# A change to a kernel

A Trainium2 kernel in raw Bass. Each change is traced through the code before it is run; then its result is given, and at the end why.

## The inputs

From the reference program:

~~~python
kernel_name = 'mk_prb_d1_jaxref_r8_73d949'
_drawn_inputs = setup_inputs
def setup_inputs(seed: int=0):
    np.random.seed(seed)
    _w = jnp.asarray
    def _L0_attn_setup():
        import jax, jax.numpy as jnp
        import numpy as np
        from math import sqrt
        ROPE_BASE = 6000.0
        def _rope_tables(seq_len, rope_dim, dtype):
            inv_freq = 1.0 / ROPE_BASE ** (jnp.arange(0, rope_dim, 2, dtype=jnp.float32) / rope_dim)
            t = jnp.arange(seq_len, dtype=jnp.float32)
            freqs = jnp.outer(t, inv_freq)
            emb = jnp.concatenate([freqs, freqs], axis=-1)
            return (jnp.cos(emb).astype(dtype), jnp.sin(emb).astype(dtype))
        def _rotate_half(x):
            x1, x2 = jnp.split(x, 2, axis=-1)
            return jnp.concatenate([-x2, x1], axis=-1)
        key = jax.random.key(seed)
        k1, k2, k3 = jax.random.split(key, 3)
        B, S, D = (2, 256, 128)
        H, DK = (16, 64)
        x = jax.random.normal(k1, (B, S, D), dtype=jnp.float32)
        W_qkv = jax.random.normal(k2, (3, H, DK, D), dtype=jnp.float32) * 0.02
        W_o = jax.random.normal(k3, (D, H * DK), dtype=jnp.float32) * 0.02
        return {'x': x, 'W_qkv': W_qkv, 'W_o': W_o}
    _L0_attn_in = _L0_attn_setup()
    def _L0_ffn_setup():
        import jax, jax.numpy as jnp
        import numpy as np
        TOP_K = 2
        key = jax.random.key(seed)
        ks = jax.random.split(key, 5)
        B, T, D, F, E = (2, 256, 128, 512, 8)
        x = jax.random.normal(ks[0], (B, T, D), dtype=jnp.float32)
        router_w = jax.random.normal(ks[1], (D, E + 1), dtype=jnp.float32) * 0.02
        router_b = jax.random.normal(ks[2], (E + 1,), dtype=jnp.float32) * 0.02
        w1 = jax.random.normal(ks[3], (E, D, F), dtype=jnp.float32) * 0.02
        w2 = jax.random.normal(ks[4], (E, F, D), dtype=jnp.float32) * 0.02
        return {'x': x, 'router_w': router_w, 'router_b': router_b, 'w1': w1, 'w2': w2}
    _L0_ffn_in = _L0_ffn_setup()
    _d = {'L0_attn_x': _L0_attn_in['x'], 'L0_attn_W_qkv': _L0_attn_in['W_qkv'], 'L0_attn_W_o': _L0_attn_in['W_o'], 'L0_ffn_router_w': _L0_ffn_in['router_w'], 'L0_ffn_router_b': _L0_ffn_in['router_b'], 'L0_ffn_w1': _L0_ffn_in['w1'], 'L0_ffn_w2': _L0_ffn_in['w2']}
    _x0 = _d['L0_attn_x']
    _d['L0_attn_x'] = jax.random.normal(jax.random.fold_in(jax.random.key(seed), 1), (32, 256, 128), dtype=_x0.dtype)
    del _x0
    return _d
def setup_inputs(seed=0):
    import zlib
    import numpy as np
    out = dict(_drawn_inputs(seed))
    spreads = {}
    factors = {'L0_ffn_router_b': 4.64,
     'L0_ffn_w1': 5.693,
     'L0_ffn_w2': 5.602,
     'L0_attn_W_qkv': 2.808,
     'L0_attn_W_o': 2.831}
    for name, (base, spread) in spreads.items():
        noise = np.random.default_rng([zlib.crc32(name.encode()), seed]).standard_normal(out[name].shape)
        drawn = base * np.exp(spread * noise) if base else spread * noise
        out[name] = jnp.asarray(drawn.astype(out[name].dtype))
    for name, factor in factors.items():
        out[name] = (out[name] * factor).astype(out[name].dtype)
    return out
~~~

## The kernel

This version passes the check below. Parts that the changes do not touch are left out, as marked.

~~~python
from contextlib import ExitStack
import concourse.bass as bass
from concourse import mybir
F32 = mybir.dt.float32
F16 = mybir.dt.float16
I16 = mybir.dt.int16
I32 = mybir.dt.int32
ALU = mybir.AluOpType
ACT = mybir.ActivationFunctionType
AX = mybir.AxisListType
P = 128
B, SEQ, D = 32, 256, 128
H, DK = 16, 64
ROPE = DK // 2
E, F = 8, 512
NT = B * SEQ // P
TPS = SEQ // P
GRP = 4
NG = H // GRP
FB = F // P
TOP = 2
MID = B // 2
PER = NT // MID
EARLY = 4
ET = 2 * P
MAX_T = NT * P // ET
TILES = TOP * NT * P // ET + E
SPARE = P
ROWS = SPARE + TILES * ET
BODY = 4
BITS = E.bit_length() - 1
BACKS = 4
LC = 16
NL = NT // LC
LQ = LC // 4
W_SCALE = 64.0
UNSCALE = 1.0 / W_SCALE
EPS = 1e-5
MASKED = 3.0e38
PW = P + 2 * P
PROLOGUE = [("rest", 0), ("rest", 1), ("rope", 0), ("rope", 1), ("rest", 2), ("rest", 3), ("rope", 2), ("rope", 3),
            ("v_low", 0), ("v_low", 1)]
PAIRS = H // 2
OPENERS = ((0, "rope", 0), (0, "rest", 0), (1, "rope", 1), (1, "rest", 1), (2, "v_high", 0), (2, "rest", 2),
           (3, "rope", 2), (3, "v_high", 1), (4, "rope", 3), (4, "rest", 3))
USUAL = ((0, "rope", 1), (0, "rest", 2), (1, "rope", 2), (1, "rest", 3), (2, "rope", 3), (2, "v_high", 0),
         (4, "v_high", 1))
AHEAD = ((5, "rest", 0), (6, "rope", 0), (7, "rest", 1))
OUTPUT_OF = {0: (5, 1), 1: (3, 2)}
LAST_OUTPUT = 6
VALUES = ((6, "v_low", 0), (7, "v_low", 1))
PJ_BANKS = 2
ROPES = 4
STACKED = 16
LO_HI = ((1, 0), (0, 1), (0, 0))
MIX_AT = 3
EARLY_AT = ((), (0, 1), (2, 3), (), (), (), (), ())
T_LAG, PV_LAG, OUT_LAG, INV_LAG, SPLIT_LAG, BACK_LAG = 1, 2, 2, 3, 4, 2
DVE_TURNED = (2, 4, 6, 8)
QUAD = 4
OUTPUTS = 3
SUMS = 2 * QUAD
OPENING, FORMER, TURN, REOPEN, LATTER, FINAL = range(6)
FILLS = (OPENING, REOPEN)
# ... lines 65 to 77 left out
UNITS = [(None, None, kind, j, 0) for kind, j in PROLOGUE]
# ... lines 79 to 84 left out
def sent_into(tile, n):
    return n if tile >= PER else 0
def attention_and_experts(nc, x, wqk, wvo, rw, rb, experts, tables, sorted_x, sorted_y, out):
    with ExitStack() as ctx:
        def sb(name, shape, dt):
            return ctx.enter_context(nc.sbuf_tensor(name, shape, dt))
        def sem(name):
            return ctx.enter_context(nc.semaphore(name))
# ... lines 93 to 111 left out
        ident = sb("ident", [P, P], F32)
# ... lines 113 to 119 left out
        def view(at, words, dt=F32):
            v = arena[:, at:at + words]
            return v if dt == F32 else v.bitcast(dt)
        STACK0, V, ROT, W, STACK1, PART, OT0, OT1, TURNED, ROPED, MASKS = (
            n * 1024 for n in (0, 4, 6, 7, 11, 15, 19, 21, 23, 24, 25))
# ... lines 125 to 133 left out
        names, at = {}, STACK1 + 3712
# ... lines 135 to 147 left out
        v_sb = view(V, 2048).rearrange("p (t n) -> p t n", t=TPS)
# ... lines 149 to 151 left out
        by_cos, by_sin = (view(TURNED + i * 512, 512).rearrange("p (c t) -> p c t", c=2) for i in range(2))
        roped = [view(ROPED + i * 512, 512).rearrange("p (c t) -> p c t", c=2) for i in range(2)]
        probs = sb("probs", [P, 4, PW], F32)
        masked = view(MASKS, 4 * PW).rearrange("p (i n) -> p i n", i=4)
        probsT = sb("probsT", [P, 4, PW], F32)
        half, variance, squares, skip = (probsT[:, 0, i * NT:(i + 1) * NT] for i in range(4))
        neg_max = sb("neg_max", [P, 4, TPS], F32)
        total = sb("total", [P, SUMS, TPS], F32)
        inv_total = sb("inv_total", [P, SUMS, TPS], F32)
        inv_parts = sb("inv_parts", [P, 2, SUMS, TPS], F16)
        ident_h = sb("ident_h", [P, P], F16)
        o_whole = sb("o_whole", [P, OUTPUTS, SEQ], F32)
        rot_q, rot_k = (view(ROT + i * 512, 2 * SEQ).rearrange("p (f t) -> p f t", f=2) for i in range(2))
        causal = sb("causal", [P, 2 * P], F32)
        raw_e = [view((OT0 if e < EARLY else PART) + e % EARLY * 2 * F, 2 * F) for e in range(E)]
        w_all = view(W, E * 2 * F, F16).rearrange("p (e l k f) -> p e l k f", e=E, l=2, k=2)
# ... lines 168 to 175 left out
        ys = [stage[:, 2 * i:2 * i + 2, :] for i in range(2)]
        bank = [ctx.enter_context(nc.psum_tensor(f"bank{i}", [P, 512], F32)) for i in range(8)]
        PJ, SC, TP = bank[0:2], bank[2:4], bank[4:6]
        PV = [b[:, 0:SEQ] for b in bank[6:8]]
        INV = [b[:, SEQ:2 * SEQ] for b in bank[6:8]]
        LG = bank[6:8]
        XB, HB, YB = bank[0:2], bank[2:6], bank[6:8]
        x_in = [sem(f"x_in{i}") for i in range(NL)]
# ... lines 184 to 186 left out
        zeroed, made = sem("zeroed"), sem("made")
# ... lines 188 to 200 left out
        k_stacked = [sem(f"k_stacked{r}") for r in range(GRP)]
        s_ready, s_masked, exp_done, inv_done, t_ready, pv_done = (sem(n) for n in (
            "s_ready", "s_masked", "exp_done", "inv_done", "t_ready", "pv_done"))
        inv_hi, inv_ready, inv_turned = (sem(n) for n in ("inv_hi", "inv_ready", "inv_turned"))
        t_out = [sem("t_out_dve"), sem("t_out_act")]
        o_out, o_scaled, o_hi, o_done = sem("o_out"), sem("o_scaled"), sem("o_hi"), sem("o_done")
        y_done = sem("y_done")
        xs_in = [sem(f"xs_in{i}") for i in range(BODY)]
        xs_ready, xs_high, xs_done = (sem(n) for n in ("xs_ready", "xs_high", "xs_done"))
# ... lines 210 to 212 left out
        gathered = [sem(f"gathered{i}") for i in range(BACKS)]
        combined, stored = sem("combined"), sem("stored")
        block = ctx.enter_context(nc.Block())
        MADE = 6
        ZEROED = 3 + E + 1 + 3
        sorted_x2 = nc.dram_tensor("sorted_x2_dram", (ROWS, D), F32, kind="Internal").ap()
        x_tiles = x.rearrange("b (t p) d -> p (b t) d", p=P)
# ... lines 220 to 224 left out
        WQK = [(4 * unit + c, head_rows(unit, c)) for unit in range(4) for c in range(4)]
        def by_head(w):
            return w.rearrange("p (r g n) -> p r g n", r=GRP, g=2)
        def evicted(b, s):
            before = sum(1 for turned in DVE_TURNED if turned <= s)
            return (t_out[0], 4 * b + before) if s in DVE_TURNED else (t_out[1], 12 * b + s + 1 - before)
        def past(b, p, lag):
            return (b, p - lag) if p >= lag else None if b in (0, MID) else (b - 1, p - lag + PAIRS)
        def former_samples(body):
            body(0, 0, OPENING)
            for b in range(1, MID - 1):
                body(b, b % 2, FORMER)
            body(MID - 1, 1, TURN)
# ... lines 238 to 241 left out
            body(B - 1, 1, FINAL)
        def units_at(b, p):
            return [(kind, j, of, u, PJ[u % PJ_BANKS]) for u, (at, period, kind, j, of) in enumerate(UNITS) if (at, period) == (b, p)]
        def due(b, p, lag):
            then = past(b, p, lag)
            return units_at(*then) if then else []
        def parts(kind, j):
# ... lines 249 to 255 left out
        def bank_free(u):
            _, _, kind, j, of = UNITS[u - PJ_BANKS]
            return read_out(kind, j, of)
        @block.sync
        def _(sp):
# ... lines 261 to 274 left out
            def load_expert(e):
                sp.dma_start(raw_e[e], experts[:, e * 2 * F:(e + 1) * 2 * F]).then_inc(raw_in[e], 16)
# ... lines 277 to 279 left out
            def stack_q(n, parity):
                sp.wait_ge(rest_lo, 4 * n + 2)
                sp.wait_ge(q_rope_lo, 2 * n + 2)
                for r in range(GRP):
                    stack(q_part, q_stack[parity], q_stacked, r)
            def stack_k(n, parity):
                sp.wait_ge(rest_lo, 4 * n + 4)
                sp.wait_ge(k_rope_lo, 2 * n + 2)
                for r in range(GRP):
                    stack(k_part, k_stack[parity], k_stacked, r)
            stack_q(0, 0)
            stack_k(0, 0)
            sp.wait_ge(split, 3)
            for e in range(EARLY):
                load_expert(e)
            clear(sorted_x2, cleared_second)
            def sample(b, parity, at):
                if at == OPENING:
                    sp.wait_ge(owned, 1)
                if at != FINAL:
                    stack_q(b + 1, 1 - parity)
                    stack_k(b + 1, 1 - parity)
                if at == TURN:
                    for r in range(GRP):
                        sp.wait_ge(q_stacked[r], STACKED * (b + 2))
                        sp.wait_ge(k_stacked[r], STACKED * (b + 2))
                    for e in range(EARLY, E):
                        load_expert(e)
                if at in (REOPEN, LATTER, FINAL):
                    store_former(b)
                if b >= MID + 2:
                    store_own(b - 2)
            def store_former(b):
                u = b - MID
                sp.wait_ge(combined, TOP * PER * u + TOP * TPS)
                tiles_at = slice(TPS * u, TPS * u + TPS) if isinstance(u, int) else bass.ds(TPS * u, TPS)
                sp.dma_start(out_tiles[:, tiles_at, :], acc[:, tiles_at, :]).then_inc(stored, 16)
            def store_own(b):
                sp.wait_ge(y_done, TPS * b + TPS)
                tiles_at = slice(TPS * b, TPS * b + TPS) if isinstance(b, int) else bass.ds(TPS * b, TPS)
                sp.dma_start(out_tiles[:, tiles_at, :], acc[:, tiles_at, :]).then_inc(stored, 16)
            former_samples(sample)
            def load(i, k):
                at = SPARE + i * ET
                for rows, to in ((sorted_x, xs), (sorted_x2, xs_second)):
                    tile = rows[at:at + ET, :] if isinstance(i, int) else rows[bass.ds(at, ET), :]
                    sp.dma_start(to[k], tile.rearrange("(k p) d -> p k d", p=P)).then_inc(xs_in[k], 16)
            for n in range(TOP):
                sp.wait_ge(sent[n], 16 * sends_until(n, NT, 0))
            sp.wait_ge(exp_done, H * MID)
            sp.wait_ge(y_done, TPS * (MID - 1))
            for i in range(BODY):
                load(i, i)
            def body(n, last):
                for k in range(BODY):
                    i = BODY * n + k
                    if not last:
                        sp.wait_ge(xs_ready, i + 1)
                        load(i + BODY, k)
                    sp.wait_ge(y2_done, i + 1)
                    at = SPARE + i * ET
                    rows = sorted_y[at:at + ET, :] if isinstance(i, int) else sorted_y[bass.ds(at, ET), :]
                    sp.dma_start(rows.rearrange("(k p) d -> p k d", p=P), ys[k % 2]).then_inc(ys_out[k % 2], 16)
            with sp.Fori(0, TILES // BODY - 1) as n:
                body(n, False)
# ... lines 345 to 350 left out
        def _(pool):
# ... lines 352 to 359 left out
            nc.gpsimd.memset(causal[:], 0.0).then_inc(zeroed, 1)
            nc.gpsimd.memset(half, -0.5).then_inc(zeroed, 1)
            for e in range(E + 1):
                nc.gpsimd.memset(rank[:, e:e + 1], float(E + 1 - e)).then_inc(zeroed, 1)
            nc.gpsimd.memset(below, 1.0).then_inc(zeroed, 1)
            nc.gpsimd.memset(ones, 1.0).then_inc(zeroed, 1)
            nc.gpsimd.memset(zero_rows, 0.0).then_inc(zeroed, 1)
            pool.wait_ge(zeroed, ZEROED)
            nc.gpsimd.affine_select(out=ident[:], in_=ident[:], compare_op=ALU.not_equal, fill=1.0, base=0,
                                    pattern=[[-1, P]], channel_multiplier=1).then_inc(made, 1)
            nc.gpsimd.affine_select(out=causal[:, P:2 * P], in_=causal[:, P:2 * P], compare_op=ALU.is_ge,
                                    fill=MASKED, base=0, pattern=[[-1, P]], channel_multiplier=1).then_inc(made, 1)
            nc.gpsimd.affine_select(out=below, in_=below, compare_op=ALU.is_gt, fill=0.0, base=0,
                                    pattern=[[1, P]], channel_multiplier=-1).then_inc(made, 1)
            nc.gpsimd.iota(lane_i[:], pattern=[[0, 1]], base=0, channel_multiplier=1).then_inc(made, 1)
            nc.gpsimd.iota(grid_i, pattern=[[1, TILES]], base=0, channel_multiplier=0).then_inc(made, 1)
            pool.wait_ge(made, MADE - 1)
            nc.gpsimd.tensor_copy(ident_h[:], ident[:]).then_inc(made, 1)
            for i in range(NL):
                ts = slice(i * LC, (i + 1) * LC)
                pool.wait_ge(var_done, i + 1)
                nc.gpsimd.tensor_tensor(rstd[:, ts], variance[:, ts], half[:, ts], ALU.pow).then_inc(rstd_done, 1)
            def rope_add(j, m):
                if j >= 2:
                    pool.wait_ge(q_rope_lo, 2 * m + j - 1)
                elif not (isinstance(m, int) and m == 0):
                    pool.wait_ge(k_rope_lo, 2 * m + j - 1)
                pool.wait_ge(turn_done, ROPES * m + j + 1)
                r = roped[j % 2]
                nc.gpsimd.tensor_tensor(r[:, 0, :], by_cos[:, 0, :], by_sin[:, 1, :], ALU.subtract)
                nc.gpsimd.tensor_tensor(r[:, 1, :], by_cos[:, 1, :], by_sin[:, 0, :], ALU.add).then_inc(rope_sum, 1)
            for j in range(ROPES):
                rope_add(j, 0)
# ... lines 393 to 450 left out
            def sample(b, parity, at):
                for p in range(PAIRS):
                    then = past(b, p, SPLIT_LAG)
                    if then:
                        o_split(8 * then[0] + then[1], then[1], then[0] % 2)
                    for kind, j, of, u, psum in due(b, p, 2):
                        if kind == "rope" and j < 2:
                            q_rope_low(j, of)
                    if b < MID:
                        if p % TOP == 0:
                            normalise_row(b, p // TOP)
                        send(b, p)
                    else:
                        gather(b, p)
                    for kind, j, of, u, psum in units_at(b, p):
                        if kind == "rope":
                            rope_add(j, of)
                    if p == MIX_AT:
                        if b >= MID:
                            mix(b)
                        elif b > 0:
                            mix(b - 1)
            def rest_of(b):
                if b == MID - 1:
                    mix(b)
                for p in range(PAIRS - SPLIT_LAG, PAIRS):
                    o_split(8 * b + p, p, b % 2)
# ... lines 478 to 486 left out
        def _(act):
# ... lines 488 to 533 left out
            for n, (kind, j) in enumerate(PROLOGUE):
# ... lines 535 to 540 left out
                if n == 1:
                    act.wait_ge(logits_done, 1)
                    nc.scalar.activation(prob, logit, ACT.Exp).then_inc(exp_logits, 1)
            def split_high(e):
                act.wait_ge(raw_in[e], 16)
                nc.scalar.activation(w_hi[:, e, :, :], raw_e[e].rearrange("p (k f) -> p k f", k=2),
                                     ACT.Copy, scale=W_SCALE).then_inc(raw_hi, 1)
            for e in range(EARLY):
                split_high(e)
            def t_evict(G, s):
                act.wait_ge(t_ready, G + 1)
                if not (isinstance(G, int) and G < 4):
                    act.wait_ge(pv_done, G - 3)
                nc.scalar.activation(probsT[:, s % 4, :], TP[s % 2][:, 0:PW], ACT.Copy).then_inc(t_out[1], 1)
            def o_copy(J, j):
                act.wait_ge(inv_turned, J + 1)
                if J >= OUTPUTS:
                    act.wait_ge(o_done, J - OUTPUTS + 1)
                nc.scalar.activation(o_whole[:, J % OUTPUTS, :], PV[j % 2], ACT.Copy).then_inc(o_out, 1)
            def exps(b, s, at_first):
                G = 16 * b + s
                act.wait_ge(s_masked, G + 1)
                if not (at_first and s < 4):
                    act.wait_ge(t_ready, G - 3)
                if not (at_first and s < SUMS) and s % QUAD == 0:
                    act.wait_ge(inv_done, G // QUAD - 1)
                for t, (at, w) in enumerate(((0, P), (P, 2 * P))):
                    last = nc.scalar.activation(probs[:, s % 4, at:at + w], masked[:, s % 4, at:at + w], ACT.Exp,
                                                bias=neg_max[:, s % 4, t:t + 1], scale=-1.0,
                                                accum_out=total[:, s % SUMS, t:t + 1])
                last.then_inc(exp_done, 1)
            def sample(b, parity, at):
                for p in range(PAIRS):
                    turned(past(b, p, OUT_LAG))
                    then = past(b, p, INV_LAG)
                    if then:
                        o_copy(8 * then[0] + then[1], then[1])
                    for s in (2 * p, 2 * p + 1):
                        exps(b, s, at == OPENING)
                    for kind, j, of, u, psum in units_at(b, p):
                        if kind == "rest":
                            rest_high(j, u, psum, of, True)
                        elif kind in ("v_low", "v_high"):
                            v_copy(kind, j, u, psum, 16 * of - 8 if kind == "v_low" else None if at == OPENING else 16 * of)
                    for kind, j, of, u, psum in due(b, p, 1):
                        if kind == "rope":
                            rope_high(j, of)
            def turned(then):
                if then:
                    for s in (2 * then[1], 2 * then[1] + 1):
                        if s not in DVE_TURNED:
                            t_evict(16 * then[0] + s, s % 4)
            def rest_of(b, at):
                turned((b, 6))
                o_copy(8 * b + 5, 5)
                turned((b, 7))
                o_copy(8 * b + 6, 6)
                if at == TURN:
                    split_high(EARLY)
                o_copy(8 * b + 7, 7)
                if at == TURN:
                    for e in range(EARLY + 1, E):
                        split_high(e)
            former_samples(sample)
            rest_of(MID - 1, TURN)
            nc.scalar.activation(warm[:], rstd[:, 0:1], ACT.Gelu)
            def xs_part(i, k):
                act.wait_ge(xs_ready, i + 1)
                if not (isinstance(i, int) and i < 2):
                    act.wait_ge(h_ready, 2 * i - 2)
                nc.scalar.activation(xs_hi[k % 2], XB[k % 2][:, 0:ET], ACT.Copy).then_inc(xs_high, 1)
            def output(i, k, first):
                act.wait_ge(y2_ready, i + 1)
                if not first:
                    act.wait_ge(ys_out[k % 2], 16 * (i // 2) if isinstance(i, int) else 8 * (i - k % 2))
                nc.scalar.activation(ys[k % 2].rearrange("p k d -> p (k d)"), YB[k % 2][:, 0:ET], ACT.Copy).then_inc(y2_done, 1)
            def body(n, first, last):
                for k in range(BODY):
                    i = BODY * n + k
                    if not (last and k == BODY - 1):
                        xs_part(i + 1, k + 1)
                    for j in range(2):
                        act.wait_ge(h_ready, 2 * i + j + 1)
                        if not (first and k < 2):
                            act.wait_ge(h_lo, 2 * i + j - 3)
                        nc.scalar.activation(hid[k % 2 * 2 + j], HB[k % 2 * 2 + j][:], ACT.Gelu, scale=UNSCALE).then_inc(h_gelu, 1)
                    act.wait_ge(h_gelu, 2 * i + 2)
                    if not (first and k < 2):
                        act.wait_ge(y2_ready, i - 1)
                    nc.scalar.activation(hid_hi[k % 2][:, 2:4, :].rearrange("p f t -> p (f t)"), hid[k % 2 * 2 + 1],
                                         ACT.Copy).then_inc(h_hi_act, 1)
                    if not (first and k == 0):
                        output(i - 1, (k - 1) % BODY, first and k <= 2)
# ... lines 634 to 643 left out
        def _(dve):
# ... lines 645 to 823 left out
            router_mix()
            def masks(b, s):
                dve.wait_ge(s_ready, 8 * b + s // 2 + 1)
                if not (b == 0 and s < 4):
                    dve.wait_ge(exp_done, 16 * b + s - 2)
                for i in range(2):
                    for t, (at, w) in enumerate(((0, P), (P, 2 * P))):
                        last = nc.vector.tensor_tensor_reduce(
                            out=masked[:, (s + i) % 4, at:at + w], in0=SC[i][:, at:at + w], in1=causal[:, 2 * P - w:2 * P],
                            scale=1.0, scalar=MASKED, op0=ALU.add, op1=ALU.min, accum_out=neg_max[:, (s + i) % 4, t:t + 1])
                    last.then_inc(s_masked, 1)
            def invert(N, n):
                dve.wait_ge(exp_done, QUAD * N + QUAD)
                of = slice(n % 2 * QUAD, n % 2 * QUAD + QUAD)
                inv, hi, lo = inv_total[:, of, :], inv_parts[:, 0, of, :], inv_parts[:, 1, of, :]
                nc.vector.reciprocal(inv, total[:, of, :]).then_inc(inv_done, 1)
                if N >= 2:
                    dve.wait_ge(inv_turned, 2 * N - 2)
                dve.wait_ge(inv_done, N + 1)
                nc.vector.scalar_tensor_tensor(hi, inv, W_SCALE, inv, ALU.mult, ALU.max).then_inc(inv_hi, 1)
                dve.wait_ge(inv_hi, N + 1)
                nc.vector.scalar_tensor_tensor(lo, inv, W_SCALE, hi, ALU.mult, ALU.subtract).then_inc(inv_ready, 1)
            def t_evict(G, s):
                dve.wait_ge(t_ready, G + 1)
                if not (isinstance(G, int) and G < 4):
                    dve.wait_ge(pv_done, G - 3)
                nc.vector.tensor_copy(probsT[:, s % 4, :], TP[s % 2][:, 0:PW]).then_inc(t_out[0], 1)
            def o_scale(J, j):
                dve.wait_ge(o_out, J + 1)
                dve.wait_ge(inv_turned, J + 1)
                whole = o_whole[:, J % OUTPUTS, :]
                nc.vector.scalar_tensor_tensor(whole, INV[j % 2], UNSCALE, whole, ALU.mult, ALU.mult).then_inc(o_scaled, 1)
            def y_add(b, t, u, psum, former):
                if former:
                    dve.wait_ge(mixed, b + 1)
                else:
                    dve.wait_ge(combined, TOP * PER * (b - MID) + TOP * PER)
                dve.wait_ge(pj_ready, u + 1)
                a = row(acc, b * TPS + t)
                nc.vector.scalar_tensor_tensor(a, psum[:, 0:D], UNSCALE, a, ALU.mult, ALU.add).then_inc(y_done, 1)
            def split_low(e):
                low(w_lo[:, e, :, :].rearrange("p k f -> p (k f)"), raw_e[e],
                    w_hi[:, e, :, :].rearrange("p k f -> p (k f)"), 4 + e).then_inc(split, 1)
            def turned(then):
                if then:
                    for s in (2 * then[1], 2 * then[1] + 1):
                        if s in DVE_TURNED:
                            t_evict(16 * then[0] + s, s % 4)
            def sample(b, parity, at):
                for p in range(PAIRS):
                    turned(past(b, p, OUT_LAG))
                    for kind, j, of, u, psum in due(b, p, 1):
                        if kind == "rest":
                            rest_low(j, psum, of)
                    masks(b, 2 * p)
                    if at == OPENING and p == 0:
                        tile_experts()
                    for e in EARLY_AT[p] if at == OPENING else ():
                        split_low(e)
                    then = past(b, p, 2)
                    if then and p % 2 == 0:
                        invert(4 * then[0] + then[1] // 2, then[1] // 2)
                    for kind, j, of, u, psum in units_at(b, p):
                        if kind == "rope":
                            turn(j, u, psum, of)
                    then = past(b, p, INV_LAG)
                    if then:
                        o_scale(8 * then[0] + then[1], then[1])
                    for kind, j, of, u, psum in due(b, p, 2):
                        if kind == "rope" and j >= 2:
                            rope_low(j, of)
                    then = past(b, p, BACK_LAG)
                    if then and b >= MID:
                        combine(*then)
                    for kind, j, of, u, psum in units_at(b, p):
                        if kind == "y":
                            y_add(of, j, u, psum, at in (FORMER, TURN))
            def rest_of(b, at):
                o_scale(8 * b + 5, 5)
                invert(4 * b + 3, 3)
                o_scale(8 * b + 6, 6)
                if at != TURN:
                    for k in range(PAIRS - BACK_LAG, PAIRS):
                        combine(b, k)
                o_scale(8 * b + 7, 7)
                if at == TURN:
                    for e in range(EARLY, E - TPS):
                        split_low(e)
                for kind, j, of, u, psum in units_at(b, PAIRS):
                    y_add(b, j, u, psum, at == TURN)
                    if at == TURN:
                        split_low(E - TPS + j)
            former_samples(sample)
            rest_of(MID - 1, TURN)
            dve.wait_ge(y_done, TPS * MID)
            def xs_part(i, k):
                dve.wait_ge(xs_high, i + 1)
# ... lines 921 to 936 left out
            def body(n, first, last):
                for k in range(BODY):
                    i = BODY * n + k
                    if not (last and k == BODY - 1):
                        xs_part(i + 1, k + 1)
                    hidden_parts(i, k, first)
# ... lines 943 to 950 left out
        def _(pe):
# ... lines 952 to 977 left out
            def unit(kind, j, b, parity, dst, free):
                if free is not None:
                    pe.wait_ge(*free)
                if kind == "y":
                    pe.wait_ge(o_done, 8 * b + 8)
                    for g in range(8):
                        last = split3(dst[:, 0:D], ot_hi[parity][:, g, j * P:(j + 1) * P], ot_lo[parity][:, g, j * P:(j + 1) * P],
                                      wo_hi[:, g, :], wo_lo[:, g, :], start=(g == 0), stop=(g == 7))
                elif kind in ("v_low", "v_high"):
                    ts = bass.ds(b * SEQ + j * P, P)
                    at = 0 if kind == "v_low" else 512
                    last = split3(dst[:], xnT_hi[:, ts], xnT_lo[:, ts], wv_hi[:, at:at + 512], wv_lo[:, at:at + 512])
                else:
                    ts = bass.ds(b * SEQ, SEQ)
                    first_g = 4 * j + (0 if kind == "rope" else 2)
                    for i, g in enumerate((first_g, first_g + 1)):
                        last = split3(dst[:, i * SEQ:(i + 1) * SEQ], wqk_hi[:, g, :], wqk_lo[:, g, :],
                                      xnT_hi[:, ts], xnT_lo[:, ts])
                last.then_inc(pj_ready, 1)
# ... lines 997 to 1014 left out
                            last = mm(SC[h][:, at:at + w], q_stack[parity][rows, r, ql, u, qs], k_stack[parity][rows, r, kl, u, 0:w],
                                      start=(n == 0), stop=(n == 2))
                last.then_inc(s_ready, 1)
            def transposes(b, p, at_first):
                for s in (2 * p, 2 * p + 1):
                    pe.wait_ge(exp_done, 16 * b + s + 1)
                    if not (at_first and p == 0):
                        pe.wait_ge(*(evicted(b, s - 2) if p else evicted(b - 1, s - 2 + H)))
                    for k in range(3):
                        last = nc.tensor.transpose(TP[s % 2][:, k * P:(k + 1) * P], probs[:, s % 4, k * P:(k + 1) * P], ident[:])
                    last.then_inc(t_ready, 1)
            def turn_sums(b, j):
                if j % 2 == 0:
                    pe.wait_ge(inv_ready, 4 * b + j // 2 + 1)
                for t in range(TPS):
                    for l in range(2):
                        for i in range(2):
                            of = inv_parts[:, l, 2 * j % SUMS + i, t:t + 1].broadcast_to([P, DK])
                            last = mm(INV[j % 2][64 * i:64 * i + 64, t * P:(t + 1) * P], of, ident_h[:], start=(l == 0), stop=(l == 1))
                last.then_inc(inv_turned, 1)
            def attend(b, j, at):
                if j % 4 == 0:
                    pe.wait_ge(v_ready, 4 * b + (2 if j == 0 else 4))
                if at == REOPEN and j == 0:
                    pe.wait_ge(y2_done, TILES)
                if not (at == OPENING and j < 2):
                    pe.wait_ge(o_scaled, 8 * b + j - 1)
                for i in range(2):
                    s = 2 * j + i
                    pe.wait_ge(*evicted(b, s))
                    rows = slice(64 * i, 64 * i + 64)
                    vs = slice(s * DK, (s + 1) * DK)
                    mm(PV[j % 2][rows, :], v_sb[:, 0, vs], probsT[:, s % 4, 0:SEQ], start=True, stop=False)
                    mm(PV[j % 2][rows, P:SEQ], v_sb[:, 1, vs], probsT[:, s % 4, SEQ:PW], start=False, stop=True).then_inc(pv_done, 1)
            def sample(b, parity, at):
                for p in range(PAIRS):
                    scores(b, 2 * p, parity, at == OPENING)
                    then = past(b, p, INV_LAG)
                    if then:
                        turn_sums(*then)
                    for kind, j, of, u, psum in units_at(b, p):
                        unit(kind, j, of, of % 2, psum, bank_free(u))
                    then = past(b, p, T_LAG)
                    if then:
                        transposes(*then, then[0] == 0)
                    then = past(b, p, PV_LAG)
                    if then:
                        attend(*then, at)
            def rest_of(b, at):
                turn_sums(b, 5)
                transposes(b, 7, False)
                attend(b, 6, at)
                turn_sums(b, 6)
                attend(b, 7, at)
                turn_sums(b, 7)
                for kind, j, of, u, psum in units_at(b, PAIRS):
                    unit(kind, j, of, of % 2, psum, bank_free(u))
            former_samples(sample)
# ... lines 1073 to 1129 left out
def rotation_tables(np):
    inv = (1.0 / np.power(np.float32(6000.0), np.arange(0, ROPE, 2, dtype=np.float32) / np.float32(ROPE))).astype(np.float32)
# ... lines 1132 to 1135 left out
    one = np.tile(one, (GRP, 1))
    return np.stack([one * np.float32(-UNSCALE / 8), one * np.float32(UNSCALE)]).astype(np.float32)
def kernel(**inputs):
# ... lines 1139 to 1164 left out
    args = [nc.dram_tensor(f"{n}_dram", a.shape, F32, kind="ExternalInput").ap() for n, a in arrays.items()]
    out = nc.dram_tensor("out_dram", (B, SEQ, D), F32, kind="ExternalOutput").ap()
    sorted_x, sorted_y = (nc.dram_tensor(n, (ROWS, D), F32, kind="Internal").ap() for n in ("sorted_x_dram", "sorted_y_dram"))
# ... lines 1168 to 1171 left out
~~~

## The check

Each version is built for the chip and then run in the instruction-level simulator with its race detector on. The run must end, and the outputs must be finite and agree with the reference within bounds. A version can fail by a data race, a semaphore race, a deadlock, NaN or inf, wrong values, a read of memory that it has not written, or a refusal by the build. The simulator fills memory that was never written with NaN and refuses most reads of bytes that still belong to an earlier tile. The race detector takes semaphore waits and drains, with what follows from them, as order. Queue order serves between TensorE's matmuls and transposes, except in the row-tile case below; on another engine it does not order a compute instruction's write after an earlier compute instruction's read, whatever the distance. It also counts as data races, when nothing orders them, two engines on one PSUM bank and 32-partition quadrant, reads included; two matmuls from different row tiles of one tiling mode into one bank and quadrant; and two Pool instructions in which different Q7 cores both read or both write the same 16 partitions, the cores being counted from each operand's start partition. A wait on an engine's compute instruction covers its earlier compute instructions. Most reads of SBUF or PSUM bytes last written under another tensor's name are refused, padding included.

## Change 1, to the kernel above

~~~diff
--- before.py
+++ after.py
@@ -45,9 +45,9 @@
            (3, "rope", 2), (3, "v_high", 1), (4, "rope", 3), (4, "rest", 3))
 USUAL = ((0, "rope", 1), (0, "rest", 2), (1, "rope", 2), (1, "rest", 3), (2, "rope", 3), (2, "v_high", 0),
          (4, "v_high", 1))
-AHEAD = ((5, "rest", 0), (6, "rope", 0), (7, "rest", 1))
-OUTPUT_OF = {0: (5, 1), 1: (3, 2)}
-LAST_OUTPUT = 6
+AHEAD = ((5, "rest", 0), (5, "rope", 0), (7, "rest", 1))
+OUTPUT_OF = {0: (6, 1), 1: (3, 2)}
+LAST_OUTPUT = 7
 VALUES = ((6, "v_low", 0), (7, "v_low", 1))
 PJ_BANKS = 2
 ROPES = 4
@@ -55,10 +55,13 @@
 LO_HI = ((1, 0), (0, 1), (0, 0))
 MIX_AT = 3
 EARLY_AT = ((), (0, 1), (2, 3), (), (), (), (), ())
-T_LAG, PV_LAG, OUT_LAG, INV_LAG, SPLIT_LAG, BACK_LAG = 1, 2, 2, 3, 4, 2
-DVE_TURNED = (2, 4, 6, 8)
+T_LAG, PV_LAG, OUT_LAG, SCALE_LAG, SPLIT_LAG, BACK_LAG = 1, 2, 2, 5, 6, 2
+DVE_TURNED = (2, 6, 10, 14)
 QUAD = 4
-OUTPUTS = 3
+MASKED_SLOTS = 2
+OUTPUTS = 2
+IN_FLIGHT = 4
+SPREADS = 3
 SUMS = 2 * QUAD
 OPENING, FORMER, TURN, REOPEN, LATTER, FINAL = range(6)
 FILLS = (OPENING, REOPEN)
@@ -152,15 +155,15 @@
         by_cos, by_sin = (view(TURNED + i * 512, 512).rearrange("p (c t) -> p c t", c=2) for i in range(2))
         roped = [view(ROPED + i * 512, 512).rearrange("p (c t) -> p c t", c=2) for i in range(2)]
         probs = sb("probs", [P, 4, PW], F32)
-        masked = view(MASKS, 4 * PW).rearrange("p (i n) -> p i n", i=4)
+        masked = view(MASKS, MASKED_SLOTS * PW).rearrange("p (i n) -> p i n", i=MASKED_SLOTS)
         probsT = sb("probsT", [P, 4, PW], F32)
         half, variance, squares, skip = (probsT[:, 0, i * NT:(i + 1) * NT] for i in range(4))
         neg_max = sb("neg_max", [P, 4, TPS], F32)
         total = sb("total", [P, SUMS, TPS], F32)
-        inv_total = sb("inv_total", [P, SUMS, TPS], F32)
-        inv_parts = sb("inv_parts", [P, 2, SUMS, TPS], F16)
-        ident_h = sb("ident_h", [P, P], F16)
+        inv_total = sb("inv_total", [P, 2, TPS, QUAD], F32)
+        inv_rows = sb("inv_rows", [P, SEQ], F32)
         o_whole = sb("o_whole", [P, OUTPUTS, SEQ], F32)
+        inv_spread = [view(MASKS + MASKED_SLOTS * PW + i * SEQ, SEQ) for i in range(SPREADS)]
         rot_q, rot_k = (view(ROT + i * 512, 2 * SEQ).rearrange("p (f t) -> p f t", f=2) for i in range(2))
         causal = sb("causal", [P, 2 * P], F32)
         raw_e = [view((OT0 if e < EARLY else PART) + e % EARLY * 2 * F, 2 * F) for e in range(E)]
@@ -176,8 +179,8 @@
         ys = [stage[:, 2 * i:2 * i + 2, :] for i in range(2)]
         bank = [ctx.enter_context(nc.psum_tensor(f"bank{i}", [P, 512], F32)) for i in range(8)]
         PJ, SC, TP = bank[0:2], bank[2:4], bank[4:6]
-        PV = [b[:, 0:SEQ] for b in bank[6:8]]
-        INV = [b[:, SEQ:2 * SEQ] for b in bank[6:8]]
+        PV = [bank[6 + i % 2][:, i // 2 * SEQ:i // 2 * SEQ + SEQ] for i in range(IN_FLIGHT)]
+        ROW = [b[0:QUAD, PW:PW + P] for b in TP]
         LG = bank[6:8]
         XB, HB, YB = bank[0:2], bank[2:6], bank[6:8]
         x_in = [sem(f"x_in{i}") for i in range(NL)]
@@ -201,9 +204,10 @@
         k_stacked = [sem(f"k_stacked{r}") for r in range(GRP)]
         s_ready, s_masked, exp_done, inv_done, t_ready, pv_done = (sem(n) for n in (
             "s_ready", "s_masked", "exp_done", "inv_done", "t_ready", "pv_done"))
-        inv_hi, inv_ready, inv_turned = (sem(n) for n in ("inv_hi", "inv_ready", "inv_turned"))
+        row_turned, row_ready = sem("row_turned"), sem("row_ready")
+        inv_in = [sem(f"inv_in{i}") for i in range(SPREADS)]
         t_out = [sem("t_out_dve"), sem("t_out_act")]
-        o_out, o_scaled, o_hi, o_done = sem("o_out"), sem("o_scaled"), sem("o_hi"), sem("o_done")
+        o_scaled, o_hi, o_done = sem("o_scaled"), sem("o_hi"), sem("o_done")
         y_done = sem("y_done")
         xs_in = [sem(f"xs_in{i}") for i in range(BODY)]
         xs_ready, xs_high, xs_done = (sem(n) for n in ("xs_ready", "xs_high", "xs_done"))
@@ -213,7 +217,7 @@
         gathered = [sem(f"gathered{i}") for i in range(BACKS)]
         combined, stored = sem("combined"), sem("stored")
         block = ctx.enter_context(nc.Block())
-        MADE = 6
+        MADE = 5
         ZEROED = 3 + E + 1 + 3
         sorted_x2 = nc.dram_tensor("sorted_x2_dram", (ROWS, D), F32, kind="Internal").ap()
         x_tiles = x.rearrange("b (t p) d -> p (b t) d", p=P)
@@ -242,6 +246,11 @@
             body(B - 1, 1, FINAL)
         def units_at(b, p):
             return [(kind, j, of, u, PJ[u % PJ_BANKS]) for u, (at, period, kind, j, of) in enumerate(UNITS) if (at, period) == (b, p)]
+        def quad_beside(pair):
+            b, j = pair
+            if j % 2 == 1 or (j == 0 and b in (0, MID)):
+                return None
+            return 4 * b + j // 2 - 1
         def due(b, p, lag):
             then = past(b, p, lag)
             return units_at(*then) if then else []
@@ -293,12 +302,28 @@
             for e in range(EARLY):
                 load_expert(e)
             clear(sorted_x2, cleared_second)
+            def spread_inverses(N):
+                sp.wait_ge(row_ready, TPS * (N + 1))
+                for i in range(2):
+                    J = 2 * N + i
+                    if J >= SPREADS:
+                        sp.wait_ge(o_scaled, J - SPREADS + 1)
+                    for h in range(2):
+                        row = inv_rows[2 * i + h:2 * i + h + 1, :]
+                        sp.dma_start(inv_spread[J % SPREADS][h * DK:(h + 1) * DK, :], row.unsqueeze(1).broadcast_to([1, DK, SEQ])
+                                     ).then_inc(inv_in[J % SPREADS], 16)
             def sample(b, parity, at):
                 if at == OPENING:
                     sp.wait_ge(owned, 1)
+                if at not in (OPENING, REOPEN):
+                    spread_inverses(4 * b - 2)
+                    spread_inverses(4 * b - 1)
                 if at != FINAL:
                     stack_q(b + 1, 1 - parity)
+                spread_inverses(4 * b)
+                if at != FINAL:
                     stack_k(b + 1, 1 - parity)
+                spread_inverses(4 * b + 1)
                 if at == TURN:
                     for r in range(GRP):
                         sp.wait_ge(q_stacked[r], STACKED * (b + 2))
@@ -309,6 +334,9 @@
                     store_former(b)
                 if b >= MID + 2:
                     store_own(b - 2)
+                if at in (TURN, FINAL):
+                    spread_inverses(4 * b + 2)
+                    spread_inverses(4 * b + 3)
             def store_former(b):
                 u = b - MID
                 sp.wait_ge(combined, TOP * PER * u + TOP * TPS)
@@ -329,6 +357,8 @@
             sp.wait_ge(exp_done, H * MID)
             sp.wait_ge(y_done, TPS * (MID - 1))
             for i in range(BODY):
+                if i == BODY - 1:
+                    sp.wait_ge(o_scaled, PAIRS * MID)
                 load(i, i)
             def body(n, last):
                 for k in range(BODY):
@@ -373,8 +403,6 @@
                                     pattern=[[1, P]], channel_multiplier=-1).then_inc(made, 1)
             nc.gpsimd.iota(lane_i[:], pattern=[[0, 1]], base=0, channel_multiplier=1).then_inc(made, 1)
             nc.gpsimd.iota(grid_i, pattern=[[1, TILES]], base=0, channel_multiplier=0).then_inc(made, 1)
-            pool.wait_ge(made, MADE - 1)
-            nc.gpsimd.tensor_copy(ident_h[:], ident[:]).then_inc(made, 1)
             for i in range(NL):
                 ts = slice(i * LC, (i + 1) * LC)
                 pool.wait_ge(var_done, i + 1)
@@ -552,11 +580,12 @@
                 if not (isinstance(G, int) and G < 4):
                     act.wait_ge(pv_done, G - 3)
                 nc.scalar.activation(probsT[:, s % 4, :], TP[s % 2][:, 0:PW], ACT.Copy).then_inc(t_out[1], 1)
-            def o_copy(J, j):
-                act.wait_ge(inv_turned, J + 1)
-                if J >= OUTPUTS:
-                    act.wait_ge(o_done, J - OUTPUTS + 1)
-                nc.scalar.activation(o_whole[:, J % OUTPUTS, :], PV[j % 2], ACT.Copy).then_inc(o_out, 1)
+            def row_copy(N, t):
+                act.wait_ge(row_turned, TPS * N + t + 1)
+                if t == 0 and N >= 1:
+                    for J in (2 * N - 2, 2 * N - 1):
+                        act.wait_ge(inv_in[J % SPREADS], 32 * (J // SPREADS + 1))
+                nc.scalar.activation(inv_rows[0:QUAD, t * P:(t + 1) * P], ROW[t], ACT.Copy).then_inc(row_ready, 1)
             def exps(b, s, at_first):
                 G = 16 * b + s
                 act.wait_ge(s_masked, G + 1)
@@ -565,16 +594,13 @@
                 if not (at_first and s < SUMS) and s % QUAD == 0:
                     act.wait_ge(inv_done, G // QUAD - 1)
                 for t, (at, w) in enumerate(((0, P), (P, 2 * P))):
-                    last = nc.scalar.activation(probs[:, s % 4, at:at + w], masked[:, s % 4, at:at + w], ACT.Exp,
+                    last = nc.scalar.activation(probs[:, s % 4, at:at + w], masked[:, s % MASKED_SLOTS, at:at + w], ACT.Exp,
                                                 bias=neg_max[:, s % 4, t:t + 1], scale=-1.0,
                                                 accum_out=total[:, s % SUMS, t:t + 1])
                 last.then_inc(exp_done, 1)
             def sample(b, parity, at):
                 for p in range(PAIRS):
                     turned(past(b, p, OUT_LAG))
-                    then = past(b, p, INV_LAG)
-                    if then:
-                        o_copy(8 * then[0] + then[1], then[1])
                     for s in (2 * p, 2 * p + 1):
                         exps(b, s, at == OPENING)
                     for kind, j, of, u, psum in units_at(b, p):
@@ -587,19 +613,19 @@
                             rope_high(j, of)
             def turned(then):
                 if then:
+                    quad = quad_beside(then)
                     for s in (2 * then[1], 2 * then[1] + 1):
+                        if quad is not None:
+                            row_copy(quad, s % 2)
                         if s not in DVE_TURNED:
                             t_evict(16 * then[0] + s, s % 4)
             def rest_of(b, at):
                 turned((b, 6))
-                o_copy(8 * b + 5, 5)
                 turned((b, 7))
-                o_copy(8 * b + 6, 6)
+                for t in range(TPS):
+                    row_copy(4 * b + 3, t)
                 if at == TURN:
-                    split_high(EARLY)
-                o_copy(8 * b + 7, 7)
-                if at == TURN:
-                    for e in range(EARLY + 1, E):
+                    for e in range(EARLY, E):
                         split_high(e)
             former_samples(sample)
             rest_of(MID - 1, TURN)
@@ -824,35 +850,33 @@
             router_mix()
             def masks(b, s):
                 dve.wait_ge(s_ready, 8 * b + s // 2 + 1)
-                if not (b == 0 and s < 4):
-                    dve.wait_ge(exp_done, 16 * b + s - 2)
+                if not (b == 0 and s < MASKED_SLOTS):
+                    dve.wait_ge(exp_done, 16 * b + s)
                 for i in range(2):
                     for t, (at, w) in enumerate(((0, P), (P, 2 * P))):
                         last = nc.vector.tensor_tensor_reduce(
-                            out=masked[:, (s + i) % 4, at:at + w], in0=SC[i][:, at:at + w], in1=causal[:, 2 * P - w:2 * P],
+                            out=masked[:, i, at:at + w], in0=SC[i][:, at:at + w], in1=causal[:, 2 * P - w:2 * P],
                             scale=1.0, scalar=MASKED, op0=ALU.add, op1=ALU.min, accum_out=neg_max[:, (s + i) % 4, t:t + 1])
                     last.then_inc(s_masked, 1)
             def invert(N, n):
                 dve.wait_ge(exp_done, QUAD * N + QUAD)
                 of = slice(n % 2 * QUAD, n % 2 * QUAD + QUAD)
-                inv, hi, lo = inv_total[:, of, :], inv_parts[:, 0, of, :], inv_parts[:, 1, of, :]
-                nc.vector.reciprocal(inv, total[:, of, :]).then_inc(inv_done, 1)
                 if N >= 2:
-                    dve.wait_ge(inv_turned, 2 * N - 2)
-                dve.wait_ge(inv_done, N + 1)
-                nc.vector.scalar_tensor_tensor(hi, inv, W_SCALE, inv, ALU.mult, ALU.max).then_inc(inv_hi, 1)
-                dve.wait_ge(inv_hi, N + 1)
-                nc.vector.scalar_tensor_tensor(lo, inv, W_SCALE, hi, ALU.mult, ALU.subtract).then_inc(inv_ready, 1)
+                    dve.wait_ge(row_turned, TPS * (N - 1))
+                nc.vector.reciprocal(inv_total[:, N % 2, :, :].rearrange("p t h -> p h t"), total[:, of, :]).then_inc(inv_done, 1)
             def t_evict(G, s):
                 dve.wait_ge(t_ready, G + 1)
                 if not (isinstance(G, int) and G < 4):
                     dve.wait_ge(pv_done, G - 3)
                 nc.vector.tensor_copy(probsT[:, s % 4, :], TP[s % 2][:, 0:PW]).then_inc(t_out[0], 1)
             def o_scale(J, j):
-                dve.wait_ge(o_out, J + 1)
-                dve.wait_ge(inv_turned, J + 1)
-                whole = o_whole[:, J % OUTPUTS, :]
-                nc.vector.scalar_tensor_tensor(whole, INV[j % 2], UNSCALE, whole, ALU.mult, ALU.mult).then_inc(o_scaled, 1)
+                last_pair = PAIRS * (MID if J < PAIRS * MID else B) - 1
+                dve.wait_ge(inv_in[J % SPREADS], 32 * (J // SPREADS + 1))
+                dve.wait_ge(pv_done, 2 * min(J + 2, last_pair) + 2)
+                if J >= OUTPUTS:
+                    dve.wait_ge(o_done, J - OUTPUTS + 1)
+                nc.vector.tensor_tensor(o_whole[:, J % OUTPUTS, :], PV[J % IN_FLIGHT], inv_spread[J % SPREADS],
+                                        ALU.mult).then_inc(o_scaled, 1)
             def y_add(b, t, u, psum, former):
                 if former:
                     dve.wait_ge(mixed, b + 1)
@@ -886,7 +910,7 @@
                     for kind, j, of, u, psum in units_at(b, p):
                         if kind == "rope":
                             turn(j, u, psum, of)
-                    then = past(b, p, INV_LAG)
+                    then = past(b, p, SCALE_LAG)
                     if then:
                         o_scale(8 * then[0] + then[1], then[1])
                     for kind, j, of, u, psum in due(b, p, 2):
@@ -899,9 +923,10 @@
                         if kind == "y":
                             y_add(of, j, u, psum, at in (FORMER, TURN))
             def rest_of(b, at):
-                o_scale(8 * b + 5, 5)
+                o_scale(8 * b + 3, 3)
                 invert(4 * b + 3, 3)
-                o_scale(8 * b + 6, 6)
+                for j in range(4, PAIRS - 1):
+                    o_scale(8 * b + j, j)
                 if at != TURN:
                     for k in range(PAIRS - BACK_LAG, PAIRS):
                         combine(b, k)
@@ -1015,6 +1040,9 @@
                             last = mm(SC[h][:, at:at + w], q_stack[parity][rows, r, ql, u, qs], k_stack[parity][rows, r, kl, u, 0:w],
                                       start=(n == 0), stop=(n == 2))
                 last.then_inc(s_ready, 1)
+            def turn_row(N, t):
+                pe.wait_ge(inv_done, N + 1)
+                nc.tensor.transpose(ROW[t], inv_total[:, N % 2, t, :], ident[:]).then_inc(row_turned, 1)
             def transposes(b, p, at_first):
                 for s in (2 * p, 2 * p + 1):
                     pe.wait_ge(exp_done, 16 * b + s + 1)
@@ -1023,35 +1051,26 @@
                     for k in range(3):
                         last = nc.tensor.transpose(TP[s % 2][:, k * P:(k + 1) * P], probs[:, s % 4, k * P:(k + 1) * P], ident[:])
                     last.then_inc(t_ready, 1)
-            def turn_sums(b, j):
-                if j % 2 == 0:
-                    pe.wait_ge(inv_ready, 4 * b + j // 2 + 1)
-                for t in range(TPS):
-                    for l in range(2):
-                        for i in range(2):
-                            of = inv_parts[:, l, 2 * j % SUMS + i, t:t + 1].broadcast_to([P, DK])
-                            last = mm(INV[j % 2][64 * i:64 * i + 64, t * P:(t + 1) * P], of, ident_h[:], start=(l == 0), stop=(l == 1))
-                last.then_inc(inv_turned, 1)
+                    quad = quad_beside((b, p))
+                    if quad is not None:
+                        turn_row(quad, s % 2)
             def attend(b, j, at):
                 if j % 4 == 0:
                     pe.wait_ge(v_ready, 4 * b + (2 if j == 0 else 4))
                 if at == REOPEN and j == 0:
                     pe.wait_ge(y2_done, TILES)
-                if not (at == OPENING and j < 2):
-                    pe.wait_ge(o_scaled, 8 * b + j - 1)
+                if not (at == OPENING and j < IN_FLIGHT):
+                    pe.wait_ge(o_scaled, 8 * b + j - IN_FLIGHT + 1)
                 for i in range(2):
                     s = 2 * j + i
                     pe.wait_ge(*evicted(b, s))
                     rows = slice(64 * i, 64 * i + 64)
                     vs = slice(s * DK, (s + 1) * DK)
-                    mm(PV[j % 2][rows, :], v_sb[:, 0, vs], probsT[:, s % 4, 0:SEQ], start=True, stop=False)
-                    mm(PV[j % 2][rows, P:SEQ], v_sb[:, 1, vs], probsT[:, s % 4, SEQ:PW], start=False, stop=True).then_inc(pv_done, 1)
+                    mm(PV[j % IN_FLIGHT][rows, :], v_sb[:, 0, vs], probsT[:, s % 4, 0:SEQ], start=True, stop=False)
+                    mm(PV[j % IN_FLIGHT][rows, P:SEQ], v_sb[:, 1, vs], probsT[:, s % 4, SEQ:PW], start=False, stop=True).then_inc(pv_done, 1)
             def sample(b, parity, at):
                 for p in range(PAIRS):
                     scores(b, 2 * p, parity, at == OPENING)
-                    then = past(b, p, INV_LAG)
-                    if then:
-                        turn_sums(*then)
                     for kind, j, of, u, psum in units_at(b, p):
                         unit(kind, j, of, of % 2, psum, bank_free(u))
                     then = past(b, p, T_LAG)
@@ -1061,12 +1080,12 @@
                     if then:
                         attend(*then, at)
             def rest_of(b, at):
-                turn_sums(b, 5)
                 transposes(b, 7, False)
                 attend(b, 6, at)
-                turn_sums(b, 6)
+                for t in range(TPS):
+                    pe.wait_ge(*evicted(b, H - TPS + t))
+                    turn_row(4 * b + 3, t)
                 attend(b, 7, at)
-                turn_sums(b, 7)
                 for kind, j, of, u, psum in units_at(b, PAIRS):
                     unit(kind, j, of, of % 2, psum, bank_free(u))
             former_samples(sample)
~~~

### Trace

1. Inventory, in diff order.
- Schedule: one `rope` unit moves to period 5, `OUTPUT_OF[0]` to period 6, `LAST_OUTPUT` to 7.
- Constants: `SCALE_LAG` 5 and `SPLIT_LAG` 6 replace 3 and 4; `DVE_TURNED` becomes (2, 6, 10, 14); masked slots fall to 2 and `OUTPUTS` to 2; four PV slots and three spread slots.
- Buffers: `inv_parts` and `ident_h` go; `inv_total` is reshaped; `inv_rows` is new; `inv_spread` sits in the old masked slots 2 and 3.
- PSUM: PV takes both halves of banks 6 and 7; `ROW` is columns 384:512 of the TP banks, partitions 0-3.
- Semaphores: `row_turned`, `row_ready`, `inv_in[3]` replace `inv_hi`, `inv_ready`, `inv_turned`, `o_out`; `MADE` is 5.
- SP: `spread_inverses` and a wait before the last first-round load. Pool: one copy removed.
- ACT: `row_copy` replaces `o_copy`. DVE: `masks`, `invert`, `o_scale`, `rest_of`. PE: `turn_row`, new `attend` waits, `rest_of`.

2. Space. `inv_spread` takes 3·256 = 768 words at MASKS+768, so the region ends at MASKS+1536, as 4·384 did. Named buffers: `o_whole` loses 1024 bytes, `inv_rows` adds 1024, and `ident_h` with `inv_parts` leave. No growth.

3. `MADE`. Five increments remain: two selects, `below`, and two iotas. The removed copy was the sixth. The count agrees.

4. Masked slots. Could `masks(b, s)` overwrite an unread slot? It waits `exp_done >= 16*b + s`, so for b=0, s=2 exps 0 and 1 have finished; for s=14, exps up to 13. Both slots are then free. `neg_max` keeps four slots. Closed.

5. PV banks. Pair J uses bank 6+J%2, half (J%4)//2. Pairs 0 and 2 share bank 6, so could DVE read pair 0 while PE writes pair 2? `o_scale(0)` waits `pv_done >= 2*min(2, 127)+2 = 6`, which is pair 2 complete. Pair 4, the next on bank 6, waits `o_scaled >= 4-4+1 = 1`. The read of pair 0 lies between. For J=126 the minimum gives 127 and a wait of 256, harmless. The first matmul's start clears bank bits, as the Trainium skill's PSUM page states, but pair 0 is finished and keeps its data. Closed.

6. `ROW` in the TP banks. `t_ready` rises before `turn_row` writes the same bank, so could an eviction collide with that write? `quad_beside` names only even pairs, s = 0,1,4,5,8,9,12,13. None is in `DVE_TURNED`, so ACT evicts them, and it runs `row_copy`, with `wait_ge(row_turned, TPS*N+t+1)`, first. The next transpose into that bank waits `evicted(b, s-2)`, later on ACT than the row copy. No collision.

7. Inverses. Quad 0: DVE inverts at period 2 after `exp_done >= 4`; PE turns it beside pair 2 at period 3; ACT copies it at period 4; SP waits `row_ready >= 2` and sends J=0 and 1. Each J adds 2·16 = 32 to `inv_in[J%3]`; J=3 waits `o_scaled >= 1` before refilling slot 0, so no later increment can meet J=0's wait. `row_copy(N,0)` waits both spreads of quad N-1 before rewriting `inv_rows`. `invert(2)` waits `row_turned >= 2`, which frees its `inv_total` slot. The reciprocal's two views are [128,4,2]; `tensor_tensor` takes one PSUM and one SBUF input. Both are legal.

8. First `inv_spread` writes follow a DVE inversion at period 2, later than the old masked writes at period 1. Before the expert phase, load 3 waits `o_scaled >= 128`. The arena views for the experts are left out, so which loads overlap is not judged.

9. SP order, opening sample: `stack_q(1)`, quad 0, `stack_k(1)`, quad 1. DVE needs J=0 at period 5 and J=2 at period 7; the last k rope unit at period 4 reaches `rope_low` at period 6, before that. What raises `owned` is left out. Middle sample b: the spread of quad 4b+1 waits ACT period 6 and `o_scale(8b)` at DVE period 5, then is needed at period 7. No cycle shows.

10. Moved units. `y` j=0 at period 6 waits `o_done` for pair 7 of the sample before; its `o_split` is at Pool period 7+6-8 = 5. The unit-building lines are left out; nothing printed contradicts them.

11. Eviction counts. `evicted(b, s)` for a DVE head is `4*b + before`: sample 0 gives 1, 2, 3, 4 for s = 2, 6, 10, 14, and ACT has 12 per sample. Do four DVE evictions actually occur in each sample? DVE `sample` calls `turned(past(b, p, OUT_LAG))` with lag 2. At p=3 pair 1 gives s=2; p=5, pair 3, s=6; p=7, pair 5, s=10. Pair 7, holding s=14, comes at p=1 of the next sample through `past`, giving (b-1, 7). For middle samples this works.

12. The last former sample, b=15. The next would be b=16=MID, and `past` returns None when `b in (0, MID)` and p < lag, so pair (15,7) is never handed to DVE `turned` from `sample`. DVE `rest_of` now reads `o_scale(8*b+3, 3)`, `invert`, `o_scale` for 4..6, then 7, the splits and `y_add`; it holds no call to `turned`. Formerly the largest DVE head was 8, pair 4, turned at p=6, so none was needed. Could ACT supply it? ACT's `rest_of` calls `turned((b, 7))`, but `if s not in DVE_TURNED` skips 14. Nobody evicts head 14 of sample 15.

13. The consequence. `t_out[0]` stops at 4·15+3 = 63. PE `rest_of` runs `transposes(15,7)` and `attend(15,6)`, then `pe.wait_ge(*evicted(15, 14))`, which asks for 64. That never comes. ACT waits on `row_turned` for quad 63, and DVE's `o_scale(125)` waits `pv_done >= 256`, which needs `attend(15,7)`. No later DVE t_evict can be reached: sample 16 follows the experts.

14. Weighing. The missing eviction of head 14 holds on every schedule and stops PE at the turn between former samples and experts. Steps 4 to 7 leave no printed race before it. The forecast is a hang.

Verdict before the run: it deadlocks (chance of passing: 3 in 100).

### Result

The version deadlocked.

~~~text
DeadlockException: Deadlock detected!
simulate(): machine quiescent with 17 timeline(s) still parked — deadlock:
  core 0 I-12984: parked on SemWait { wait: SyncWait { sync_type: semaphore, id: 164, ant_name: Some("pv_done"), wait_mode: sem_ge_imm, wait_value: Some(256), wait_reg: None }, receive_overhead_ns: 11 }
  core 0 I-22242: parked on SemWait { wait: SyncWait { sync_type: semaphore, id: 170, ant_name: Some("t_out_dve"), wait_mode: sem_ge_imm, wait_value: Some(64), wait_reg: None }, receive_overhead_ns: 12 }
  core 0 I-3322: parked on SemWait { wait: SyncWait { sync_type: semaphore, id: 172, ant_name: Some("o_scaled"), wait_mode: sem_ge_imm, wait_value: Some(126), wait_reg: None }, receive_overhead_ns: 35 }
[cut]
~~~

## Trying a fix

Steps 12 and 13 found this fault: `t_out_dve` at 64 is PE's wait for head 14 of sample 15, and `pv_done` at 256 is DVE's in `o_scale(125, 5)`. `o_scaled` at 126 is likely Pool's split. The message is cut. Sample 31 has the same slip.

~~~diff
--- before.py
+++ after.py
@@ -926,4 +926,5 @@
                 o_scale(8 * b + 3, 3)
                 invert(4 * b + 3, 3)
+                turned((b, 7))
                 for j in range(4, PAIRS - 1):
                     o_scale(8 * b + j, j)
~~~

DVE now evicts head 14 before `o_scale(125, 5)`, raising `t_out_dve` to 64, and later to 128 in sample 31. Its own waits, `t_ready >= 255` and `pv_done >= 251`, are met by `transposes(15, 7)` and `attend(15, 5)`, both ahead of PE's parked wait. `turn_row` follows the eviction, so the bank is safe. No buffer grows. The risk is a fault the hang hid: left-out expert views over `inv_spread`, unit order, or `o_split` waits. Chance of passing: 73 in 100.

The patched version passed the check.

The pass confirms that the eviction of head 14 was what the run lacked, and on the simulator the arena views, unit order and `o_split` waits named as risks hid no second fault; the patched version was not run on a chip. The patch cures the fault and keeps the whole change, head 14's place on DVE included. That sample 31 has the same slip rests on a left-out call of `rest_of`, which the one patched line serves too.

## Why change 1 failed

The rule comes from the code: a counted wait needs increments that add up to its count, so a lagged item that `past` no longer hands out must be issued elsewhere, or the count changed; here the patch issues it in the epilogue of DVE, whose evictions are counted. Before the change the largest head in `DVE_TURNED` was 8, of pair 4, which DVE evicted at period 6 of the same sample. A chip would hang too, since the debugging page of the Trainium skill names unsatisfiable semaphore waits as a cause of hangs; not run.

The trace in hindsight. The forecast was right, by the real cause. Steps 11 to 13 decided it, and they hold. The result shows the waits for 64 and 256; the 63 follows from the code.

Step 13 says "PE `rest_of` runs `transposes(15,7)` and `attend(15,6)`, then `pe.wait_ge(*evicted(15, 14))`, which asks for 64": correct, since `H - TPS + t` is 14 at t=0; the first wait for 64 is there, before `attend(b, 7, at)`.

The pass of the patched version bears out the race and order verdicts of steps 4 to 9 on the simulator. Steps 8, 9 and 10 rested partly on left-out lines, the arena views, what raises `owned` and the unit building, and the pass shows no fault there.

To carry over. When heads or tiles are moved to another engine's share with a lag, check that the engine's epilogue drains every lagged item, above all where a boundary makes the lag helper return nothing.
